# A change to a kernel

A Trainium2 kernel in raw Bass for eight cores. Each change is traced through the code before it is run; then its result is given, and at the end why.

## The inputs

From the reference program:

~~~python
kernel_name = 'mk_seq_preln_d1_jaxref_1024_1b8c1d'
def setup_inputs(seed: int = 0):
    np.random.seed(seed)
    _w = jnp.asarray
    def _L0_attn_setup():
        import jax, jax.numpy as jnp
        import numpy as np
        B, L, D, H = (2, 2048, 1024, 16)
        HD = D // H
        key = jax.random.key(seed)
        ks = jax.random.split(key, 5)
        s = 0.02
        return {'x': jax.random.normal(ks[0], (B, L, D), dtype=jnp.float32), 'Wqkv': jax.random.normal(ks[1], (D, 3 * D), dtype=jnp.float32) * s, 'bqkv': jnp.zeros((3 * D,), dtype=jnp.float32), 'Wproj': jax.random.normal(ks[2], (D, D), dtype=jnp.float32) * s, 'bproj': jnp.zeros((D,), dtype=jnp.float32)}
    _L0_attn_in = _L0_attn_setup()
    def _L0_ffn_setup():
        import jax, jax.numpy as jnp
        import numpy as np
        key = jax.random.key(seed)
        k1, k2, k3, k4, k5 = jax.random.split(key, 5)
        d_in, d_out, r = (1024, 1024, 32)
        x = jax.random.normal(k1, (8, 8192, d_in), dtype=jnp.float32)
        W = jax.random.normal(k2, (d_out, d_in), dtype=jnp.float32) * (1.0 / np.sqrt(d_in))
        b = jax.random.normal(k3, (d_out,), dtype=jnp.float32) * 0.01
        V_r = jax.random.normal(k4, (d_in, r), dtype=jnp.float32) * (1.0 / np.sqrt(d_in))
        C = jax.random.normal(k5, (d_out, r), dtype=jnp.float32) * (1.0 / np.sqrt(r))
        return {'x': x, 'W': W, 'b': b, 'V_r': V_r, 'C': C}
    _L0_ffn_in = _L0_ffn_setup()
    _d = {
        "L0_attn_x": _L0_attn_in["x"],
        "L0_attn_Wqkv": _L0_attn_in["Wqkv"],
        "L0_attn_bqkv": _L0_attn_in["bqkv"],
        "L0_attn_Wproj": _L0_attn_in["Wproj"],
        "L0_attn_bproj": _L0_attn_in["bproj"],
        "L0_ffn_W": _L0_ffn_in["W"],
        "L0_ffn_b": _L0_ffn_in["b"],
        "L0_ffn_V_r": _L0_ffn_in["V_r"],
        "L0_ffn_C": _L0_ffn_in["C"],
    }
    _x0 = _d["L0_attn_x"]
    _d["L0_attn_x"] = jax.random.normal(jax.random.fold_in(jax.random.key(seed), 1), (8, 2048, 1024), dtype=_x0.dtype)
    del _x0
    return _d
~~~

## The kernel

This version passes the check below.

~~~python
import numpy as np
import ml_dtypes
from contextlib import ExitStack
import concourse.bass as bass
import concourse.mybir as mybir
F32 = mybir.dt.float32
BF16 = mybir.dt.bfloat16
AF = mybir.ActivationFunctionType
ALU = mybir.AluOpType
bfdt = ml_dtypes.bfloat16
D = 1024
KC = 8
H = 16
NP = H // 2
NQ = H // 4
DMA16 = 16
P_BUFS = 6
class Queue:
    def __init__(self, engine):
        self.engine = engine
        self.passed = {}
    def wait_ge(self, sem, value):
        if value > self.passed.get(sem.name, 0):
            self.passed[sem.name] = value
            self.engine.wait_ge(sem, value)
class Work:
    def __init__(self):
        self.items = []
        self.end_of = {}
    def unit(self, kind, *args):
        if kind in ("XT", "HT", "VRT", "CT"):
            self.items.append((2.1, ("U", (kind, *args), 0, True)))
            self.end_of[(kind, *args)] = len(self.items)
        elif kind == "WE":
            self.items.append((3.5, ("U", (kind, *args), 0, True)))
            self.end_of[(kind, *args)] = len(self.items)
        else:
            self.part(0, kind, *args)
            self.part(1, kind, *args)
    def part(self, half, *unit):
        self.items.append((4.0, ("U", unit, half, half == 1)))
        self.end_of[unit] = len(self.items)
    def numbered(self):
        units = [step[1] for _, step in self.items if step[0] == "U" and step[3]]
        number = {u: n for n, u in enumerate(units)}
        self.items = [(cost, ("U", number[step[1]], *step[2:]) if step[0] == "U" else step) for cost, step in self.items]
        return units
    def side(self, *step):
        self.items.append((0.0, step))
def beside(T, G):
    w = Work()
    def ln_a(t):
        w.side("ST", t)
        w.side("RS", t)
    def ln_s(t):
        w.side("ST", t)
    def ln_r(t):
        w.side("RS", t)
    def ln_b(t):
        w.side("NR", t)
        if 7 <= t < T - 3:
            w.side("LD", t + 3)
    ln_a(0)
    ln_a(1)
    ln_b(0)
    w.unit("XT", 0)
    ln_a(2)
    ln_b(1)
    w.unit("XT", 1)
    ln_a(3)
    ln_b(2)
    w.unit("XT", 2)
    ln_b(3)
    w.part(0, "V", 0, 0, 0)
    w.unit("XT", 3)
    for t in range(1, 4):
        w.part(0, "V", 0, t, 0)
    ln_a(4)
    ln_a(5)
    ln_b(4)
    for t in range(4):
        w.part(1, "V", 0, t, 0)
    w.unit("XT", 4)
    ln_a(6)
    ln_b(5)
    w.unit("XT", 5)
    ln_a(7)
    ln_b(6)
    w.unit("V", 1, 0, 0)
    w.unit("XT", 6)
    ln_b(7)
    w.unit("V", 1, 1, 0)
    w.unit("XT", 7)
    w.unit("V", 1, 2, 0)
    w.unit("V", 1, 3, 0)
    for tb in range(2):
        for t in range(4):
            w.unit("V", tb, t, 1)
    w.side("TB")
    for p in range(2):
        w.unit("Q", 0, p)
        w.unit("K", 0, p)
    head = len(w.items)
    w.side("LD", 8)
    w.side("LD", 9)
    for p in range(2, NP):
        w.unit("Q", 0, p)
        w.unit("K", 0, p)
    for tb in range(1, G):
        nxt = 4 * (tb + 1)
        if tb == G - 1:
            w.unit("VRT")
            w.unit("CT")
        chains = [("V", tb, tt, half) for tt in range(4) for half in range(2)] if tb > 1 else []
        if tb < G - 1:
            chains += [(kind, tb, p) for p in range(NP) for kind in ("Q", "K")]
        else:
            chains += [("Q", tb, p) for p in range(NP)] + [("K", tb, p) for p in range(NP)]
        each = len(chains) // 4
        for k, chain in enumerate(chains):
            if nxt < T and k % each == 0:
                ln_s(nxt + k // each)
            if nxt < T and k % each == 1:
                ln_r(nxt + k // each)
            if nxt < T and k % each == 2:
                ln_b(nxt + k // each)
            if nxt < T and k % each == 3:
                w.unit("XT", nxt + k // each)
            w.unit(*chain)
            if chain == ("V", G - 1, 3, 1):
                w.side("LBP")
            if chain == ("Q", G - 1, 0):
                for t in range(T, T + 3):
                    w.side("LD", t)
            if chain == ("Q", G - 1, NP - 1):
                w.side("LWF")
            if chain == ("K", G - 1, NP - 1):
                w.side("LWP", 0)
                for t in range(T + 3, T + 5):
                    w.side("LD", t)
    for dc in range(KC):
        for oh in range(2):
            w.unit("WE", dc, oh)
            if 0 < 2 * dc + oh < KC:
                w.side("LWP", 2 * dc + oh)
    def stats(i):
        if i + 5 < T:
            w.side("LD", T + i + 5)
        if i + 3 < T:
            w.side("XB", i + 3, 0)
            w.side("XB", i + 3, 1)
        ln_s(T + i)
    def norm(i):
        w.side("NR", T + i)
        w.side("X2B", i, 0)
        w.side("X2B", i, 1)
    def ffn(i, half):
        w.unit("F", i, half)
        if half == 1:
            w.side("OUT", i)
    n = T - 2
    for i in range(3):
        w.side("XB", i, 0)
        w.side("XB", i, 1)
    w.unit("P", 0, 0)
    w.unit("P", 0, 1)
    stats(0)
    w.unit("P", 1, 0)
    ln_r(T)
    norm(0)
    w.unit("P", 1, 1)
    stats(1)
    w.unit("HT", 0)
    ln_r(T + 1)
    for i in range(2, n):
        w.unit("P", i, 0)
        norm(i - 1)
        w.unit("P", i, 1)
        stats(i)
        ffn(i - 2, 0)
        ln_r(T + i)
        w.unit("HT", i - 1)
        ffn(i - 2, 1)
    norm(n - 1)
    mid = len(w.items)
    ffn(n - 2, 0)
    w.unit("HT", n - 1)
    ffn(n - 2, 1)
    w.unit("P", n, 0)
    w.unit("P", n, 1)
    stats(n)
    ln_r(T + n)
    w.unit("P", n + 1, 0)
    norm(n)
    w.unit("P", n + 1, 1)
    stats(n + 1)
    ln_r(T + n + 1)
    ffn(n - 1, 0)
    w.unit("HT", n)
    norm(n + 1)
    ffn(n - 1, 1)
    ffn(n, 0)
    w.unit("HT", n + 1)
    ffn(n, 1)
    ffn(n + 1, 0)
    ffn(n + 1, 1)
    return w, head, mid
def schedule(T, G):
    w, head, mid = beside(T, G)
    units = w.numbered()
    B = T // 2
    batches = [(g, q, b) for g in range(B) for q in range(NQ) for b in range(g + 1)]
    place = {x: j for j, x in enumerate(batches)}
    weight = [sum(0.1 + 0.46 * (2 - max(0, ki - 2 * g)) + (0.3 if ki >= 2 * g else 0.0) for ki in (2 * b, 2 * b + 1))
              for g, q, b in batches]
    weight = [x + (0.3 if j > 1 and batches[j - 2][2] == batches[j - 2][0] else 0.0) for j, x in enumerate(weight)]
    done = [0.0]
    for cost, _ in w.items:
        done.append(done[-1] + cost)
    due = [(len(batches), mid)]
    for tb in range(G):
        for p in range(NP):
            if tb > 0 or p > 1:
                due.append((max(place[2 * tb, p // 2, 0] - 2, 0), w.end_of["Q", tb, p]))
                due.append((max(place[2 * tb, p // 2, 2 * tb] - 2, 0), w.end_of["K", tb, p]))
        if tb > 1:
            due.append((place[2 * tb, 0, 2 * tb] - 1, w.end_of["V", tb, 3, 1]))
    opens = {w.end_of["P", t, 0] - 2 + half: place[t // 2, NQ - 1, t // 2] + 3 for t in range(T - 2) for half in range(2)}
    steps = [step for _, step in w.items[:head]]
    at = head
    credit = 0.0
    first = {}
    n = 0
    for j, batch in enumerate(batches):
        g, q, b = batch
        first[batch] = n
        for ki in (2 * b, 2 * b + 1):
            steps.append(("S", n, g, q, ki))
            n += 1
        rate = 0.0
        for jd, upto in due:
            if jd >= j and upto > at:
                rate = max(rate, (done[upto] - done[at]) / sum(weight[j:jd + 1]))
        credit += rate * weight[j]
        while at < mid and opens.get(at, 0) <= j and (w.items[at][0] <= 2 * credit or j == len(batches) - 1):
            steps.append(w.items[at][1])
            credit -= w.items[at][0]
            at += 1
        if j > 0:
            g0, q0, b0 = batches[j - 1]
            for ki in (2 * b0, 2 * b0 + 1):
                steps.append(("PV", first[batches[j - 1]] + ki % 2, g0, q0, ki))
            if b0 == g0:
                steps.append(("NE", NQ * g0 + q0, g0, q0))
        if j > 1:
            g0, q0, b0 = batches[j - 2]
            if b0 == g0:
                steps.append(("NM", NQ * g0 + q0, g0, q0))
    assert at == mid
    g, q, b = batches[-1]
    for ki in (2 * b, 2 * b + 1):
        steps.append(("PV", first[batches[-1]] + ki % 2, g, q, ki))
    steps.append(("NE", NQ * g + q, g, q))
    steps.append(("NM", NQ * g + q, g, q))
    steps += [step for _, step in w.items[at:]]
    before_attention = sum(1 for s in steps[:head] if s[0] == "U" and s[3])
    after_attention = sum(1 for s in steps[:steps.index(("NE", NQ * g + q, g, q))] if s[0] == "U" and s[3])
    return steps, units, before_attention, after_attention
def build_nc(L):
    T = L // 128
    G = L // 512
    assert L % 512 == 0
    nc = bass.Bass("TRN2", target_bir_lowering=False)
    x_d = nc.dram_tensor("x", [L, D], F32, kind="ExternalInput")
    wqkv_d = nc.dram_tensor("wqkv", [D, 3 * D], F32, kind="ExternalInput")
    bqkv_d = nc.dram_tensor("bqkv", [3 * D], F32, kind="ExternalInput")
    wproj_d = nc.dram_tensor("wproj", [D, D], F32, kind="ExternalInput")
    bproj_d = nc.dram_tensor("bproj", [D], F32, kind="ExternalInput")
    wffn_d = nc.dram_tensor("wffn", [D, D], F32, kind="ExternalInput")
    bffn_d = nc.dram_tensor("bffn", [D], F32, kind="ExternalInput")
    vr_d = nc.dram_tensor("vr", [D, 32], F32, kind="ExternalInput")
    cmat_d = nc.dram_tensor("cmat", [D, 32], F32, kind="ExternalInput")
    identb_d = nc.dram_tensor("identb", [128, 128], BF16, kind="ExternalInput")
    identf_d = nc.dram_tensor("identf", [66, 66], F32, kind="ExternalInput")
    tri01_d = nc.dram_tensor("tri01", [128, 128], BF16, kind="ExternalInput")
    y_d = nc.dram_tensor("y", [L, D], F32, kind="ExternalOutput")
    x_t = x_d.rearrange("(a p) n -> a p n", p=128)
    y_t = y_d.rearrange("(a p) n -> a p n", p=128)
    steps, units, n_head, n_mid = schedule(T, G)
    number = {u: n for n, u in enumerate(units)}
    n_steps = sum(1 for s in steps if s[0] == "S")
    last_step = {NQ * s[2] + s[3]: s[1] for s in steps if s[0] == "S"}
    masked = {}
    for s in steps:
        if s[0] == "S" and s[4] >= 2 * s[2]:
            masked[s[1]] = len(masked) + 1
    by_act = [*range(2 * T - 2, 2 * T)]
    out_act = [("XT", t) for t in range(8)] + [("HT", t) for t in range(T - 2, T)]
    out_act += [("V", t // 4, t % 4, half) for t in range(8) for half in range(2)]
    xa_at = {t: i + 1 for i, t in enumerate(by_act)}
    nr_at = {t: i + 1 for i, t in enumerate(s[1] for s in steps if s[0] == "NR" and s[1] not in xa_at)}
    ua_at = {n: i + 1 for i, n in enumerate(sorted(number[u] for u in out_act))}
    ue_at = {n: i + 1 for i, n in enumerate(n for n in range(len(units)) if n not in ua_at)}
    st_at = {t: i + 1 for i, t in enumerate(s[1] for s in steps if s[0] == "ST")}
    def bank_of(n):
        if n < n_head or n >= n_mid:
            return n % 6
        return n % 2
    in_bank, last_in = [], {}
    for n in range(len(units)):
        in_bank.append(last_in.get(bank_of(n)))
        last_in[bank_of(n)] = n
    head_last = {bank_of(n): n for n in range(n_head)}
    with ExitStack() as ctx:
        E = ctx.enter_context
        wq = E(nc.sbuf_tensor("wq", [128, KC, D], BF16))
        wk = E(nc.sbuf_tensor("wk", [128, KC, D], BF16))
        wv = E(nc.sbuf_tensor("wv", [128, KC, D], BF16))
        k_fm = E(nc.sbuf_tensor("k_fm", [128, NP, L], BF16))
        qa = E(nc.sbuf_tensor("qa", [128, NP, L], BF16))
        v_sb = E(nc.sbuf_tensor("v_sb", [128, T, D], BF16))
        xnt = E(nc.sbuf_tensor("xnt", [128, 2, KC, 512], BF16))
        p_sb = E(nc.sbuf_tensor("p_sb", [128, P_BUFS, 4, 256], BF16))
        x_in = E(nc.sbuf_tensor("x_in", [128, 3, D], F32))
        xn_b = E(nc.sbuf_tensor("xn_b", [128, 2, D], BF16))
        bfn_bc = E(nc.sbuf_tensor("bfn_bc", [128, D], F32))
        bpj_bc = E(nc.sbuf_tensor("bpj_bc", [128, D], F32))
        o_sb = E(nc.sbuf_tensor("o_sb", [128, 2, 2, 256], F32))
        r_sb = E(nc.sbuf_tensor("r_sb", [128, 2, 256], F32))
        tri01 = E(nc.sbuf_tensor("tri01_sb", [128, 128], BF16))
        id_b = E(nc.sbuf_tensor("id_b", [128, 128], BF16))
        id_f = E(nc.sbuf_tensor("id_f", [66, 66], F32))
        ones = E(nc.sbuf_tensor("ones", [128, 32], BF16))
        bqkvT = E(nc.sbuf_tensor("bqkvT", [128, 24], F32))
        bqkv_sb = E(nc.sbuf_tensor("bqkv_sb", [24, 128], F32))
        stats = E(nc.sbuf_tensor("stats", [128, 4, 12], F32))
        mv = E(nc.sbuf_tensor("mv", [128, 4, 2], F32))
        ln_t = E(nc.sbuf_tensor("ln_t", [128, 4], F32))
        rstd = E(nc.sbuf_tensor("rstd", [128, 4], F32))
        negmr = E(nc.sbuf_tensor("negmr", [128, 4], F32))
        warm = E(nc.sbuf_tensor("warm", [128, 1], F32))
        eps_t = E(nc.sbuf_tensor("eps_t", [128, 1], F32))
        vr_st = E(nc.sbuf_tensor("vr_st", [128, KC, 32], BF16))
        c_st = E(nc.sbuf_tensor("c_st", [128, KC, 32], BF16))
        sc = E(nc.psum_tensor("sc", [128, 2, 2, 512], F32))
        pv_o = E(nc.psum_tensor("pv_o", [128, 2, 256], F32))
        pv_d = E(nc.psum_tensor("pv_d", [128, 256], F32))
        fb = E(nc.psum_tensor("fb", [128, 2, 512], F32))
        w_st = wq
        wproj = wk
        weff = wv
        x2 = wq.rearrange("p (a b) n -> p a (b n)", b=2)
        spare = xnt[:, 0, :, :].rearrange("p c n -> p (c n)")
        vrT = spare[0:32, 0:1024]
        cT = spare[0:32, 1024:2048]
        hT = spare[:, 2048:4096].rearrange("p (a c n) -> p a c n", a=2, c=KC)
        def x2_of(i):
            return x2[:, i % 4, :].bitcast(F32)
        d_idb = E(nc.semaphore("d_idb"))
        d_init = E(nc.semaphore("d_init"))
        d_x = [E(nc.semaphore(f"d_x{i}")) for i in range(7)]
        d_r = [E(nc.semaphore(f"d_r{i}")) for i in range(5)]
        d_y = [E(nc.semaphore(f"d_y{i}")) for i in range(4)]
        d_w = [E(nc.semaphore(f"d_w{i}")) for i in range(7)]
        d_bf = E(nc.semaphore("d_bf"))
        d_bp = E(nc.semaphore("d_bp"))
        d_vc = E(nc.semaphore("d_vc"))
        d_wf = E(nc.semaphore("d_wf"))
        d_wp = E(nc.semaphore("d_wp"))
        s_tb = E(nc.semaphore("s_tb"))
        s_u = E(nc.semaphore("s_u"))
        s_s = E(nc.semaphore("s_s"))
        s_pv = E(nc.semaphore("s_pv"))
        s_const = E(nc.semaphore("s_const"))
        s_stat = E(nc.semaphore("s_stat"))
        s_mv = E(nc.semaphore("s_mv"))
        s_nm = E(nc.semaphore("s_nm"))
        s_xn = E(nc.semaphore("s_xn"))
        s_ue = E(nc.semaphore("s_ue"))
        s_ua = E(nc.semaphore("s_ua"))
        s_xa = E(nc.semaphore("s_xa"))
        s_oe = E(nc.semaphore("s_oe"))
        s_on = E(nc.semaphore("s_on"))
        s_ao = E(nc.semaphore("s_ao"))
        s_ln = E(nc.semaphore("s_ln"))
        s_rstd = E(nc.semaphore("s_rstd"))
        s_exp = E(nc.semaphore("s_exp"))
        s_ld = E(nc.semaphore("s_ld"))
        s_rd = E(nc.semaphore("s_rd"))
        s_mask = E(nc.semaphore("s_mask"))
        s_xb = E(nc.semaphore("s_xb"))
        s_x2b = E(nc.semaphore("s_x2b"))
        block = E(nc.Block())
        def bank(n):
            b = bank_of(n)
            return fb[:, b, :] if b < 2 else sc[:, (b - 2) // 2, (b - 2) % 2, :]
        def bank_bf(n):
            return bank(n).bitcast(BF16)
        def x_use(n):
            return n if n < 3 else n - 4
        def x_tile(n):
            if n >= T:
                i = (n - T) % 5
                return x_in[:, i, :] if i < 3 else xnt[:, 1, 4 * i - 12:4 * i - 8, :].rearrange("p c n -> p (c n)").bitcast(F32)
            if 3 <= n < 7:
                return k_fm[:, 10 - n, :].bitcast(F32)
            return x_in[:, x_use(n) % 3, :]
        def x_sem(n):
            if n >= T:
                return d_r[(n - T) % 5]
            return d_x[n] if 3 <= n < 7 else d_x[x_use(n) % 3]
        def x_landed(n):
            if n >= T:
                return DMA16 * ((n - T) // 5 + 1)
            return DMA16 if 3 <= n < 7 else DMA16 * (x_use(n) // 3 + 1)
        def xn_of(t):
            return v_sb[:, 8 + t, :] if t < 8 else xn_b[:, t % 2, :]
        def freed(n):
            return (s_ua, ua_at[n]) if n in ua_at else (s_ue, ue_at[n])
        def evacuated(*unit):
            return freed(number[unit])
        def turned(t):
            return ("XT", t) if t < T else ("HT", t - T)
        def normed(t):
            return (s_xa, xa_at[t]) if t in xa_at else (s_xn, nr_at[t])
        def sync_program(e):
            sy = Queue(e)
            e.dma_start(out=id_b[:], in_=identb_d.ap()).then_inc(d_idb, DMA16)
            for n in range(4):
                e.dma_start(out=x_tile(n), in_=x_t[n]).then_inc(x_sem(n), DMA16)
            sy.wait_ge(d_w[0], DMA16)
            sy.wait_ge(*normed(0))
            for n in range(4, 8):
                e.dma_start(out=x_tile(n), in_=x_t[n]).then_inc(x_sem(n), DMA16)
            e.dma_start(out=id_f[:], in_=identf_d.ap()).then_inc(d_init, DMA16)
            e.dma_start(out=tri01[:], in_=tri01_d.ap()).then_inc(d_init, DMA16)
            e.dma_start(out=bqkv_sb[0:16, :], in_=bqkv_d.rearrange("(a b) -> a b", b=128)[0:16, :]).then_inc(d_init, DMA16)
            bv_r = bqkv_d.rearrange("(a b) -> a b", a=3)[2].rearrange("(q h d i) -> d q h i", h=4, d=2, i=32)
            for d in range(2):
                e.dma_start(out=bqkv_sb[16 + 4 * d:20 + 4 * d, :].rearrange("q (h i) -> q h i", h=4), in_=bv_r[d]).then_inc(d_init, DMA16)
            for s in steps:
                if s[0] == "LD":
                    n = s[1]
                    if n == 8:
                        sy.wait_ge(d_w[6], DMA16)
                    if n < T:
                        k = x_use(n) - 3
                        sy.wait_ge(*normed(k if k < 3 else k + 4))
                    elif n < T + 3:
                        sy.wait_ge(*normed(n - 3))
                    elif n < T + 5:
                        sy.wait_ge(s_u, number["K", G - 1, NP - 1] + 1)
                    else:
                        sy.wait_ge(*evacuated("P", n - 5 - T, 1))
                    e.dma_start(out=x_tile(n), in_=x_t[n % T]).then_inc(x_sem(n), DMA16)
                elif s[0] == "LBP":
                    e.dma_start(out=bfn_bc[:], in_=bffn_d.rearrange("(a b) -> a b", a=1).broadcast_to((128, D))).then_inc(d_bf, DMA16)
                    e.dma_start(out=bpj_bc[:], in_=bproj_d.rearrange("(a b) -> a b", a=1).broadcast_to((128, D))).then_inc(d_bp, DMA16)
                elif s[0] == "OUT":
                    i = s[1]
                    sy.wait_ge(*evacuated("F", i, 1))
                    e.dma_start(out=y_t[i], in_=x2_of(i)).then_inc(d_y[i % 4], DMA16)
            for i in range(4):
                sy.wait_ge(d_y[i], DMA16 * (T // 4))
        def pool_program(e):
            po = Queue(e)
            wqkv_r = wqkv_d.rearrange("(c p) n -> p c n", p=128)
            po.wait_ge(d_x[0], DMA16)
            for i in range(2):
                e.dma_start(out=wv[:, 4 * i:4 * i + 4, 0:512],
                            in_=wqkv_r[:, 4 * i:4 * i + 4, 2 * D:2 * D + 512]).then_inc(d_w[i], DMA16)
            po.wait_ge(x_sem(5), x_landed(5))
            for i, (dst, col, half) in enumerate([(wv, 2, 1), (wq, 0, 0), (wk, 1, 0), (wq, 0, 1), (wk, 1, 1)]):
                e.dma_start(out=dst[:, :, 512 * half:512 * half + 512],
                            in_=wqkv_r[:, :, D * col + 512 * half:D * col + 512 * half + 512]).then_inc(d_w[2 + i], DMA16)
            e.dma_start(out=vr_st[:], in_=vr_d.rearrange("(c p) n -> p c n", p=128)).then_inc(d_vc, DMA16)
            e.dma_start(out=c_st[:], in_=cmat_d.rearrange("(c p) n -> p c n", p=128)).then_inc(d_vc, DMA16)
            for s in steps:
                if s[0] == "S" and s[1] in masked:
                    _, n, g, q, ki = s
                    off = 128 * (ki - 2 * g)
                    part = p_sb[:, n % P_BUFS, :, off:off + 128]
                    po.wait_ge(d_init, 5 * DMA16)
                    po.wait_ge(s_exp, n + 1)
                    e.tensor_tensor(part, part, tri01[:].unsqueeze(1).broadcast_to((128, 4, 128)), ALU.mult).then_inc(s_mask, 1)
                elif s[0] == "LWF":
                    po.wait_ge(s_u, number["Q", G - 1, NP - 1] + 1)
                    e.dma_start(out=w_st[:], in_=wffn_d.rearrange("(r p) n -> p r n", p=128)).then_inc(d_wf, DMA16)
                elif s[0] == "LWP":
                    po.wait_ge(s_u, number["K", G - 1, NP - 1] + 1)
                    c = s[1]
                    e.dma_start(out=wproj[:, c, :], in_=wproj_d.rearrange("(q h d i) n -> q d h i n", h=4, d=2, i=32)[c // 2, c % 2]).then_inc(d_wp, DMA16)
                elif s[0] == "XB":
                    n = T + s[1]
                    cols = slice(512 * s[2], 512 * s[2] + 512)
                    po.wait_ge(d_bp, DMA16)
                    po.wait_ge(x_sem(n), x_landed(n))
                    e.tensor_tensor(x_tile(n)[:, cols], x_tile(n)[:, cols], bpj_bc[:, cols], ALU.add).then_inc(s_xb, 1)
                elif s[0] == "X2B":
                    i = s[1]
                    cols = slice(512 * s[2], 512 * s[2] + 512)
                    po.wait_ge(d_bf, DMA16)
                    po.wait_ge(*normed(T + i))
                    e.tensor_tensor(x2_of(i)[:, cols], x2_of(i)[:, cols], bfn_bc[:, cols], ALU.add).then_inc(s_x2b, 1)
        def tensor_program(e):
            pe = Queue(e)
            def chain(n, part, lhsT, rhs):
                for kc in range(4 * part, 4 * part + 4):
                    if n_head <= n < n_mid:
                        for c in range(0, 128, 32):
                            i = e.matmul(bank(n)[c:c + 32, :], lhsT(kc)[:, c:c + 32], rhs(kc), start=(kc == 0),
                                         stop=(kc == KC - 1), tile_position=(0, c), skip_group_check=True)
                    else:
                        i = e.matmul(bank(n), lhsT(kc), rhs(kc), start=(kc == 0), stop=(kc == KC - 1))
                if part == 1:
                    i.then_inc(s_u, 1)
            for s in steps:
                if s[0] == "TB":
                    pe.wait_ge(d_init, 5 * DMA16)
                    e.transpose(pv_o[0:128, 0, 0:24], bqkv_sb[0:24, 0:128], id_f[0:24, 0:24]).then_inc(s_tb, 1)
                elif s[0] == "U":
                    _, n, part, _ = s
                    kind, *a = units[n]
                    if part == 0 and in_bank[n] is not None:
                        pe.wait_ge(*freed(in_bank[n]))
                    if part == 0 and n >= n_mid and bank_of(n) >= 2:
                        pe.wait_ge(s_exp, n_steps)
                    if kind == "XT":
                        t = a[0]
                        pe.wait_ge(d_idb, DMA16)
                        pe.wait_ge(*normed(t))
                        for c in range(KC):
                            i = e.transpose(bank_bf(n)[:, c * 128:(c + 1) * 128], xn_of(t)[:, c * 128:(c + 1) * 128], id_b[:])
                        i.then_inc(s_u, 1)
                    elif kind == "V":
                        tb, tt, half = a
                        pe.wait_ge(d_w[part if half == 0 else 2], DMA16)
                        pe.wait_ge(*freed(number["XT", 4 * tb + tt]))
                        chain(n, part, lambda kc: xnt[:, tb % 2, kc, tt * 128:(tt + 1) * 128],
                              lambda kc: wv[:, kc, half * 512:(half + 1) * 512])
                    elif kind in ("Q", "K"):
                        tb, p = a
                        pe.wait_ge(d_w[3 + (kind == "K") + 2 * (p // 4)], DMA16)
                        pe.wait_ge(*freed(number["XT", 4 * tb + 3]))
                        src = wq if kind == "Q" else wk
                        chain(n, part, lambda kc: src[:, kc, p * 128:(p + 1) * 128], lambda kc: xnt[:, tb % 2, kc, :])
                    elif kind in ("VRT", "CT"):
                        src = vr_st if kind == "VRT" else c_st
                        pe.wait_ge(d_vc, 2 * DMA16)
                        for c in range(KC):
                            i = e.transpose(bank_bf(n)[0:32, c * 128:(c + 1) * 128], src[:, c, :], id_b[:])
                        i.then_inc(s_u, 1)
                    elif kind == "WE":
                        dc, oh = a
                        pe.wait_ge(d_wf, DMA16)
                        pe.wait_ge(*evacuated("CT"))
                        e.matmul(bank(n), vrT[:, dc * 128:(dc + 1) * 128], cT[:, oh * 512:(oh + 1) * 512], start=True, stop=False)
                        for j in range(4):
                            i = e.matmul(bank(n)[:, j * 128:(j + 1) * 128], w_st[:, 4 * oh + j, dc * 128:(dc + 1) * 128], id_b[:],
                                         start=False, stop=(j == 3))
                        i.then_inc(s_u, 1)
                    elif kind == "P":
                        t, half = a
                        pe.wait_ge(d_wp, KC * DMA16)
                        pe.wait_ge(s_ao, NQ * (t // 2 + 1))
                        chain(n, part, lambda kc: qa[:, kc, t * 128:(t + 1) * 128], lambda kc: wproj[:, kc, half * 512:(half + 1) * 512])
                    elif kind == "HT":
                        t = a[0]
                        pe.wait_ge(*normed(T + t))
                        for c in range(KC):
                            i = e.transpose(bank_bf(n)[:, c * 128:(c + 1) * 128], xn_of(T + t)[:, c * 128:(c + 1) * 128], id_b[:])
                        i.then_inc(s_u, 1)
                    elif kind == "F":
                        t, half = a
                        pe.wait_ge(*freed(number["HT", t]))
                        pe.wait_ge(*evacuated("WE", KC - 1, 1))
                        chain(n, part, lambda kc: hT[:, t % 2, kc, :], lambda kc: weff[:, kc, half * 512:(half + 1) * 512])
                elif s[0] == "S":
                    _, n, g, q, ki = s
                    off = 128 * max(0, ki - 2 * g)
                    for p in (2 * q, 2 * q + 1):
                        pe.wait_ge(*evacuated("Q", g // 2, p))
                        pe.wait_ge(*evacuated("K", ki // 4, p))
                    if n < 2:
                        for bk in (2 + 2 * n, 3 + 2 * n):
                            pe.wait_ge(*freed(head_last[bk]))
                    else:
                        pe.wait_ge(s_exp, n - 1)
                    for pp in range(2):
                        for hd in range(2):
                            i = e.matmul(sc[:, n % 2, hd, 256 * pp + off:256 * pp + 256],
                                         k_fm[64 * hd:64 * hd + 64, 2 * q + pp, ki * 128:(ki + 1) * 128],
                                         qa[64 * hd:64 * hd + 64, 2 * q + pp, g * 256 + off:(g + 1) * 256], start=True, stop=True,
                                         tile_position=(64 * hd, 0), skip_group_check=True)
                    i.then_inc(s_s, 1)
                elif s[0] == "PV":
                    _, n, g, q, ki = s
                    off = 128 * max(0, ki - 2 * g)
                    m = NQ * g + q
                    pe.wait_ge(s_exp, n + 1)
                    if n in masked:
                        pe.wait_ge(s_mask, masked[n])
                    pe.wait_ge(*evacuated("V", ki // 4, ki % 4, q // 2))
                    if ki == 0:
                        pe.wait_ge(s_const, 3)
                        if m > 0:
                            pe.wait_ge(s_oe, m)
                    for d in range(2):
                        for h in range(4):
                            e.matmul(pv_o[32 * h:32 * h + 32, d, off:256], v_sb[:, ki, 256 * q + 64 * h + 32 * d:256 * q + 64 * h + 32 * d + 32],
                                     p_sb[:, n % P_BUFS, 2 * (h % 2) + h // 2, off:256], start=(ki == 0 and d == 0),
                                     stop=(ki == 2 * g + 1), tile_position=(0, 32 * h), skip_group_check=True)
                    if ki == 0 and m > 0:
                        pe.wait_ge(s_ld, m)
                    for h in range(4):
                        i = e.matmul(pv_d[32 * h:32 * h + 32, off:256], ones[:],
                                     p_sb[:, n % P_BUFS, 2 * (h % 2) + h // 2, off:256], start=(ki == 0), stop=(ki == 2 * g + 1),
                                     tile_position=(0, 32 * h), skip_group_check=True)
                    i.then_inc(s_pv, 1)
        def vector_program(e):
            dv = Queue(e)
            e.memset(eps_t[:], 1e-5).then_inc(s_const, 1)
            e.memset(ones[:], 1.0).then_inc(s_const, 1)
            for s in steps:
                if s[0] == "TB":
                    dv.wait_ge(s_tb, 1)
                    e.tensor_copy(bqkvT[:], pv_o[0:128, 0, 0:24]).then_inc(s_const, 1)
                elif s[0] == "ST":
                    t = s[1]
                    b = t % 4
                    k = st_at[t]
                    if t < T:
                        src = x_tile(t)
                        dv.wait_ge(x_sem(t), x_landed(t))
                    else:
                        src = x2_of(t - T)
                        dv.wait_ge(*evacuated("P", t - T, 1))
                    if t >= 4:
                        dv.wait_ge(s_mv, st_at[t - 4])
                    e.bn_stats(stats[:, b, 0:6], src[:, 0:512]).then_inc(s_stat, 1)
                    e.bn_stats(stats[:, b, 6:12], src[:, 512:1024]).then_inc(s_stat, 1)
                    dv.wait_ge(s_stat, 2 * k)
                    if t >= 4:
                        dv.wait_ge(*normed(t - 4))
                    e.bn_aggr(mv[:, b, :], stats[:, b, :]).then_inc(s_mv, 1)
                elif s[0] == "NR":
                    t = s[1]
                    b = t % 4
                    src = x_tile(t) if t < T else x2_of(t - T)
                    dv.wait_ge(s_mv, st_at[t])
                    dv.wait_ge(s_rstd, st_at[t])
                    if t in xa_at:
                        e.tensor_scalar(negmr[:, b:b + 1], mv[:, b, 0:1], rstd[:, b:b + 1], -1.0, ALU.mult, ALU.mult).then_inc(s_nm, 1)
                    else:
                        if t >= 10:
                            dv.wait_ge(s_u, number[turned(t - 2)] + 1)
                        e.tensor_scalar(xn_of(t), src, mv[:, b, 0:1], rstd[:, b:b + 1], ALU.subtract, ALU.mult).then_inc(s_xn, 1)
                elif s[0] == "NE":
                    m = s[1]
                    dv.wait_ge(s_pv, last_step[m] + 1)
                    if m > 1:
                        dv.wait_ge(s_ao, m - 1)
                    e.tensor_copy(o_sb[:, m % 2, :, :], pv_o[:]).then_inc(s_oe, 1)
                elif s[0] == "NM":
                    _, m, g, q = s
                    o = o_sb[:, m % 2, :, :]
                    dv.wait_ge(s_oe, m + 1)
                    dv.wait_ge(s_rd, m + 1)
                    e.tensor_tensor(o, o, r_sb[:, m % 2, :].unsqueeze(1).broadcast_to((128, 2, 256)), ALU.mult).then_inc(s_on, 1)
                    dv.wait_ge(s_on, m + 1)
                    e.tensor_tensor(qa[:, 2 * q:2 * q + 2, g * 256:(g + 1) * 256], o,
                                    bqkvT[:, 16 + q:24:4].unsqueeze(2).broadcast_to((128, 2, 256)), ALU.add).then_inc(s_ao, 1)
                elif s[0] == "U" and s[3] and s[1] not in ua_at:
                    n = s[1]
                    kind, *a = units[n]
                    dv.wait_ge(s_u, n + 1)
                    if kind == "XT":
                        t = a[0]
                        tb = t // 4
                        if tb >= 2:
                            dv.wait_ge(s_u, number["K", tb - 2, NP - 1] + 1)
                        e.tensor_copy(xnt[:, tb % 2, :, (t % 4) * 128:(t % 4 + 1) * 128],
                                      bank_bf(n).rearrange("p (c n) -> p c n", c=KC)).then_inc(s_ue, 1)
                    elif kind == "V":
                        tb, tt, half = a
                        e.tensor_copy(v_sb[:, 4 * tb + tt, half * 512:(half + 1) * 512], bank(n)).then_inc(s_ue, 1)
                    elif kind in ("Q", "K"):
                        tb, p = a
                        dst = qa if kind == "Q" else k_fm
                        c = p if kind == "Q" else NP + p
                        dv.wait_ge(s_const, 3)
                        e.tensor_scalar(dst[:, p, tb * 512:(tb + 1) * 512], bank(n), bqkvT[:, c:c + 1], None, ALU.add).then_inc(s_ue, 1)
                    elif kind in ("VRT", "CT"):
                        e.tensor_copy(vrT if kind == "VRT" else cT, bank_bf(n)[0:32, :]).then_inc(s_ue, 1)
                    elif kind == "WE":
                        dc, oh = a
                        e.tensor_copy(weff[:, dc, oh * 512:(oh + 1) * 512], bank(n)).then_inc(s_ue, 1)
                    elif kind == "P":
                        t, half = a
                        dv.wait_ge(s_xb, 2 * t + half + 1)
                        if t >= 4:
                            dv.wait_ge(d_y[t % 4], DMA16 * (t // 4))
                        e.tensor_tensor(x2_of(t)[:, half * 512:(half + 1) * 512], bank(n),
                                        x_tile(T + t)[:, half * 512:(half + 1) * 512], ALU.add).then_inc(s_ue, 1)
                    elif kind == "HT":
                        t = a[0]
                        if t >= 2:
                            dv.wait_ge(s_u, number["F", t - 2, 1] + 1)
                        e.tensor_copy(hT[:, t % 2, :, :], bank_bf(n).rearrange("p (c n) -> p c n", c=KC)).then_inc(s_ue, 1)
                    elif kind == "F":
                        t, half = a
                        part = x2_of(t)[:, half * 512:(half + 1) * 512]
                        dv.wait_ge(s_x2b, 2 * t + half + 1)
                        e.tensor_tensor(part, bank(n), part, ALU.add).then_inc(s_ue, 1)
        def scalar_program(e):
            ac = Queue(e)
            ac.wait_ge(s_const, 1)
            e.activation(warm[:], eps_t[:], AF.Ln, bias=0.0, scale=1.0)
            for s in steps:
                if s[0] == "RS":
                    t = s[1]
                    b = t % 4
                    ac.wait_ge(s_const, 1)
                    ac.wait_ge(s_mv, st_at[t])
                    if t >= 4:
                        ac.wait_ge(*normed(t - 4))
                    e.activation(ln_t[:, b:b + 1], mv[:, b, 1:2], AF.Ln, bias=eps_t[:], scale=1.0).then_inc(s_ln, 1)
                    ac.wait_ge(s_ln, st_at[t])
                    e.activation(rstd[:, b:b + 1], ln_t[:, b:b + 1], AF.Exp, bias=0.0, scale=-0.5).then_inc(s_rstd, 1)
                elif s[0] == "NR" and s[1] in xa_at:
                    t = s[1]
                    b = t % 4
                    ac.wait_ge(s_nm, xa_at[t])
                    ac.wait_ge(s_u, number[turned(t - 2)] + 1)
                    e.activation(xn_of(t), x2_of(t - T), AF.Identity, bias=negmr[:, b:b + 1], scale=rstd[:, b:b + 1]).then_inc(s_xa, 1)
                elif s[0] == "U" and s[3] and s[1] in ua_at:
                    n = s[1]
                    kind, *a = units[n]
                    t = a[0]
                    ac.wait_ge(s_u, n + 1)
                    if kind == "V":
                        tb, tt, half = a
                        e.activation(v_sb[:, 4 * tb + tt, half * 512:(half + 1) * 512], bank(n), AF.Copy).then_inc(s_ua, 1)
                        continue
                    if kind == "XT":
                        dst = xnt[:, t // 4 % 2, :, (t % 4) * 128:(t % 4 + 1) * 128]
                    else:
                        ac.wait_ge(s_u, number["F", t - 2, 1] + 1)
                        dst = hT[:, t % 2, :, :]
                    e.activation(dst, bank_bf(n).rearrange("p (c n) -> p c n", c=KC), AF.Copy).then_inc(s_ua, 1)
                elif s[0] == "S":
                    _, n, g, q, ki = s
                    off = 128 * max(0, ki - 2 * g)
                    ac.wait_ge(s_s, n + 1)
                    if n >= P_BUFS:
                        ac.wait_ge(s_pv, n - P_BUFS + 1)
                    e.activation(p_sb[:, n % P_BUFS, :, off:256],
                                 sc[:, n % 2, :, :].rearrange("p b (h c) -> p (b h) c", h=2)[:, :, off:256], AF.Exp, bias=0.0, scale=0.125).then_inc(s_exp, 1)
                elif s[0] == "NE":
                    m = s[1]
                    ac.wait_ge(s_pv, last_step[m] + 1)
                    if m > 1:
                        ac.wait_ge(s_ao, m - 1)
                    e.activation(r_sb[:, m % 2, :], pv_d[:], AF.Ln, bias=0.0, scale=1.0).then_inc(s_ld, 1)
                    ac.wait_ge(s_ld, m + 1)
                    e.activation(r_sb[:, m % 2, :], r_sb[:, m % 2, :], AF.Exp, bias=0.0, scale=-1.0).then_inc(s_rd, 1)
        block.sync(sync_program)
        block.gpsimd(pool_program)
        block.tensor(tensor_program)
        block.vector(vector_program)
        block.scalar(scalar_program)
    return nc
_NC_CACHE = {}
def _get_nc(L):
    if L not in _NC_CACHE:
        _NC_CACHE[L] = build_nc(L)
    return _NC_CACHE[L]
def _consts():
    i, j = np.meshgrid(np.arange(128), np.arange(128), indexing="ij")
    tri01 = np.where(i <= j, np.float32(1.0), np.float32(0.0)).astype(bfdt)
    return {
        "identb": np.eye(128, dtype=np.float32).astype(bfdt),
        "identf": np.eye(66, dtype=np.float32),
        "tri01": tri01,
    }
def make_in_maps(x, Wqkv, bqkv, Wproj, bproj, W, b, V_r, C):
    shared = {
        "wqkv": np.ascontiguousarray(np.asarray(Wqkv, dtype=np.float32)),
        "bqkv": np.ascontiguousarray(np.asarray(bqkv, dtype=np.float32)),
        "wproj": np.ascontiguousarray(np.asarray(Wproj, dtype=np.float32)),
        "bproj": np.ascontiguousarray(np.asarray(bproj, dtype=np.float32)),
        "wffn": np.ascontiguousarray(np.asarray(W, dtype=np.float32)),
        "bffn": np.ascontiguousarray(np.asarray(b, dtype=np.float32)),
        "vr": np.ascontiguousarray(np.asarray(V_r, dtype=np.float32)),
        "cmat": np.ascontiguousarray(np.asarray(C, dtype=np.float32)),
        **_consts(),
    }
    return [dict(shared, x=np.ascontiguousarray(x[bi])) for bi in range(x.shape[0])]
def kernel(L0_attn_x, L0_attn_Wqkv, L0_attn_bqkv, L0_attn_Wproj, L0_attn_bproj,
           L0_ffn_W, L0_ffn_b, L0_ffn_V_r, L0_ffn_C):
    from concourse.bass_utils import run_bass_kernel_spmd
    x = np.ascontiguousarray(np.asarray(L0_attn_x, dtype=np.float32))
    B, L, _ = x.shape
    nc = _get_nc(L)
    in_maps = make_in_maps(x, L0_attn_Wqkv, L0_attn_bqkv, L0_attn_Wproj, L0_attn_bproj,
                           L0_ffn_W, L0_ffn_b, L0_ffn_V_r, L0_ffn_C)
    res = run_bass_kernel_spmd(nc, in_maps, core_ids=list(range(B)))
    return np.stack([np.asarray(res.results[bi]["y"]) for bi in range(B)], axis=0)
~~~

## The check

Each version is built for the chip and then run in the instruction-level simulator with its race detector on. The run must end, and the outputs must be finite and agree with the reference within bounds. A version can fail by a data race, a semaphore race, a deadlock, NaN or inf, wrong values, a read of memory that it has not written, or a refusal by the build. The simulator fills memory that was never written with NaN and refuses most reads of bytes that still belong to an earlier tile. The race detector takes semaphore waits and drains, with what follows from them, as order. Queue order serves between TensorE's matmuls and transposes, except in the row-tile case below; on another engine it does not order a compute instruction's write after an earlier compute instruction's read, whatever the distance. It also counts as data races, when nothing orders them, two engines on one PSUM bank and 32-partition quadrant, reads included; two matmuls from different row tiles of one tiling mode into one bank and quadrant; and two Pool instructions in which different Q7 cores both read or both write the same 16 partitions, the cores being counted from each operand's start partition. A wait on an engine's compute instruction covers its earlier compute instructions. Most reads of SBUF or PSUM bytes last written under another tensor's name are refused, padding included.

## Change 1, to the kernel above

~~~diff
--- before.py
+++ after.py
@@ -115,7 +115,7 @@
         if tb < G - 1:
             chains += [(kind, tb, p) for p in range(NP) for kind in ("Q", "K")]
         else:
-            chains += [("Q", tb, p) for p in range(NP)] + [("K", tb, p) for p in range(NP)]
+            chains = [("Q", tb, p) for p in range(NP)] + chains + [("K", tb, p) for p in range(NP)]
         each = len(chains) // 4
         for k, chain in enumerate(chains):
             if nxt < T and k % each == 0:
@@ -134,15 +134,19 @@
                     w.side("LD", t)
             if chain == ("Q", G - 1, NP - 1):
                 w.side("LWF")
+            if chain[:2] == ("K", G - 1):
+                p = chain[2]
+                if 3 <= p < 7:
+                    w.side("LWP", 0, 2 * p - 6)
+                    w.side("LWP", 0, 2 * p - 5)
+                if p >= 4:
+                    w.unit("WE", 2 * p - 8, 0)
+                    if p < 6:
+                        w.side("XB", 0, p % 2)
+                    w.unit("WE", 2 * p - 7, 0)
             if chain == ("K", G - 1, NP - 1):
-                w.side("LWP", 0)
                 for t in range(T + 3, T + 5):
                     w.side("LD", t)
-    for dc in range(KC):
-        for oh in range(2):
-            w.unit("WE", dc, oh)
-            if 0 < 2 * dc + oh < KC:
-                w.side("LWP", 2 * dc + oh)
     def stats(i):
         if i + 5 < T:
             w.side("LD", T + i + 5)
@@ -159,21 +163,30 @@
         if half == 1:
             w.side("OUT", i)
     n = T - 2
-    for i in range(3):
-        w.side("XB", i, 0)
-        w.side("XB", i, 1)
-    w.unit("P", 0, 0)
+    for i in range(2):
+        for c in range(4 * i, 4 * i + 4):
+            w.side("LWP", 1, c)
+        w.unit("P", i, 0)
+        w.side("XB", 1, i)
+        w.unit("WE", 2 * i, 1)
+        w.unit("WE", 2 * i + 1, 1)
     w.unit("P", 0, 1)
+    w.side("XB", 2, 0)
     stats(0)
-    w.unit("P", 1, 0)
+    w.unit("WE", 4, 1)
+    w.unit("WE", 5, 1)
     ln_r(T)
+    w.unit("P", 1, 1)
+    w.side("XB", 2, 1)
     norm(0)
-    w.unit("P", 1, 1)
+    w.unit("WE", 6, 1)
+    w.unit("WE", 7, 1)
+    w.unit("HT", 0)
     stats(1)
-    w.unit("HT", 0)
-    ln_r(T + 1)
     for i in range(2, n):
         w.unit("P", i, 0)
+        if i == 2:
+            ln_r(T + 1)
         norm(i - 1)
         w.unit("P", i, 1)
         stats(i)
@@ -366,7 +379,7 @@
         d_bp = E(nc.semaphore("d_bp"))
         d_vc = E(nc.semaphore("d_vc"))
         d_wf = E(nc.semaphore("d_wf"))
-        d_wp = E(nc.semaphore("d_wp"))
+        d_wp = [E(nc.semaphore(f"d_wp{i}")) for i in range(2)]
         s_tb = E(nc.semaphore("s_tb"))
         s_u = E(nc.semaphore("s_u"))
         s_s = E(nc.semaphore("s_s"))
@@ -487,9 +500,11 @@
                     po.wait_ge(s_u, number["Q", G - 1, NP - 1] + 1)
                     e.dma_start(out=w_st[:], in_=wffn_d.rearrange("(r p) n -> p r n", p=128)).then_inc(d_wf, DMA16)
                 elif s[0] == "LWP":
-                    po.wait_ge(s_u, number["K", G - 1, NP - 1] + 1)
-                    c = s[1]
-                    e.dma_start(out=wproj[:, c, :], in_=wproj_d.rearrange("(q h d i) n -> q d h i n", h=4, d=2, i=32)[c // 2, c % 2]).then_inc(d_wp, DMA16)
+                    _, half, c = s
+                    cols = slice(512 * half, 512 * half + 512)
+                    po.wait_ge(s_u, number["K", G - 1, 4 * half + 3] + 1)
+                    e.dma_start(out=wproj[:, c, cols],
+                                in_=wproj_d.rearrange("(q h d i) n -> q d h i n", h=4, d=2, i=32)[c // 2, c % 2][:, :, cols]).then_inc(d_wp[half], DMA16)
                 elif s[0] == "XB":
                     n = T + s[1]
                     cols = slice(512 * s[2], 512 * s[2] + 512)
@@ -561,7 +576,7 @@
                         i.then_inc(s_u, 1)
                     elif kind == "P":
                         t, half = a
-                        pe.wait_ge(d_wp, KC * DMA16)
+                        pe.wait_ge(d_wp[half], KC * DMA16)
                         pe.wait_ge(s_ao, NQ * (t // 2 + 1))
                         chain(n, part, lambda kc: qa[:, kc, t * 128:(t + 1) * 128], lambda kc: wproj[:, kc, half * 512:(half + 1) * 512])
                     elif kind == "HT":
~~~

### Trace

1. The hunks, in order, with L=2048, so T=16, G=4, B=8, n=14.
 - `chains` for tb=3 becomes Q(8), V(8), K(8). This moves the reads of wq and wv and the LD, LBP and LWF side steps.
 - In the K(3,p) stream: LWP half 0 for p=3..6, WE(.,0) for p=4..7, XB(0,0) and XB(0,1) at p=4,5. The old WE/LWP loop is gone.
 - The prologue of the projection: LWP half 1, P, WE(.,1), XB(1,.), XB(2,.), `stats`, `norm`, HT(0) in a new order. `ln_r(T + 1)` moves after P(2,0).
 - `d_wp` becomes two semaphores. LWP takes a column half and waits on K(3,4*half+3). P waits `d_wp[half]`.

2. Does Q first harm any buffer? LWF writes w_st = wq after `number["Q", G - 1, NP - 1] + 1`, which covers every Q. V(3) reads wv, and weff = wv is first written by the WE(0,0) copy after its own s_u; every V(3) precedes it on the TensorE queue. VRT and CT land in xnt slot 0, last read by the tb=2 chains, all issued earlier on TensorE. Slot 1 is refilled by LD 19 and 20 only after K(3,7). These orders hold.

3. Does LWP overwrite a live wk? K(3,p) reads columns p*128 to p*128+127. Half 0 is columns 0..511, that is p=0..3, and LWP half 0 waits for K(3,3). Half 1 waits for K(3,7). The pairs at p=3,4,5,6 are c=0,1 / 2,3 / 4,5 / 6,7; half 1 gets c=0..3 and 4..7. Each `d_wp` reaches 8*16=128, which P waits for in full. P(0,1) comes after both half-1 groups. The source slice is [4,32,512] against [128,512], the old form with half the columns, still a cast from the Pool queue. Closed by `po.wait_ge(s_u, number["K", G - 1, 4 * half + 3] + 1)`, and for P's reads by `pe.wait_ge(d_wp[half], KC * DMA16)`.

4. Does x2 overwrite w_st early? x2_of(i) is wq rows 2i and 2i+1. WE(.,0) reads rows 0..3; WE(.,1) reads rows 4..7. P(0) and P(1) write rows 0..3, after all WE(.,0), the last being at p=7. P(2) writes rows 4,5 after WE(7,1), and P(3) rows 6,7 later still. The vector copy of P waits `s_u, n + 1`, and matmuls finish in program order, so the earlier reads are covered. F waits for `evacuated("WE", KC - 1, 1)`, still the last WE in order.

5. Statistics: ST order 16, 17, 18 and RS order 16, 17, 18 agree with `st_at`. ST 17 follows P(1,1). RS 17 precedes NR 17 in the steps. NR 16 and NR 17 wait for XT 14 and XT 15. No count moves out of step here.

6. s_xb is a plain counter: the copy of P(t,half) waits `dv.wait_ge(s_xb, 2 * t + half + 1)`. That needs the Pool order (0,0),(0,1),(1,0),(1,1),(2,0),(2,1),(3,0),(3,1). The order by hand:
 - K(3,4): XB(0,0) makes 1. K(3,5): XB(0,1) makes 2.
 - The loop `w.side("XB", 1, i)`: 3 and 4.
 - After P(0,1): `w.side("XB", 2, 0)` makes 5.
 - Then `stats(0)`, whose body has `w.side("XB", i + 3, 0)` and `w.side("XB", i + 3, 1)`: XB(3,0) makes 6, XB(3,1) makes 7.
 - After P(1,1): `w.side("XB", 2, 1)` makes 8.
 The old code ran XB for i=0..2 before `stats(0)`, so this order is new.

7. Consequence: P(2,1) waits s_xb >= 6. XB(3,0) meets that. The copy reads `x_tile(T + t)[:, 512:1024]` of x_in slot 2, and XB(2,1) reads and writes exactly those bytes on Pool two instructions later. P(2,0) waits 5, correct; P(3,1) waits 8, too late to help P(2,1), since it follows on the same queue.

8. Could another path order XB(2,1) before the copy of P(2,1)? Pool signals by s_xb, s_x2b, s_mask and its DMAs. s_x2b is first awaited at F(0,0), after P(2,1). The LWP DMAs were issued before XB(2,1). The remaining path is a mask issued after XB(2,1), whose PV on TensorE precedes P(2,1); the copy's s_u wait would then carry it.

9. Placement under `schedule`: masks occur in diagonal batches, places 83 (g=5, q=3) and 90 (g=6, q=0). The middle items cost 96 (tb 0), 136.4, 200.4 and 224.2, then 53 to XB(2,1): cumulative 710. P(2,1) ends at about 735; the total to mid is about 1128. The batch weights sum to about 308. The early dues push out the first 96 by j=1; afterwards the mid due dominates at about 3.4 per unit of weight. Cumulative 710 falls at weight about 185, j about 85; 735 at about 192, j about 88. The mask of j=83 is on Pool before XB(2,1); that of j=90 has its PV at j=91, after P(2,1). So no mask lies between, with a margin of a couple of batches in this estimate.

10. Later traffic on the slot: LD 23 refills it after `evacuated("P", 2, 1)`, a wait that does not cover XB(2,1) either. XB(3,.) itself waits for its landed tile, so no hang follows.

11. Deadlock check: each new wait names something earlier in the step order (K(3,3), K(3,7), LD 16 to 20, LBP before the K stream). The V(3) due, place[6,0,6]-1=89, is met ahead of time, since V(3) is through by cumulative 565.

12. Weighing: buffers, weight halves and semaphores hold, but the s_xb sequence is permuted, so vector reads x_in slot 2, columns 512..1023, with no order against Pool's XB(2,1). Only the estimated placement of masks could hide it, and it does not appear to. A data race is forecast; wrong values would only come behind it.

Verdict before the run: it fails with a data race (chance of passing: 5 in 100).

### Result

The version failed with a data race.

~~~text
RaceCondition: Single-core race (core 0)
READ(x_in) without proper synchronization with prior op WRITE(x_in) which is Pool instruction #86, but this READ is only synchronized with Pool instructions through #84.
Prior Instruction I-288 :  PL TensorTensor out=[dt.float32@x_in_set+2560:[[3072, 128], [1, 512]]] in=[dt.float32@x_in_set+2560:[[3072, 128], [1, 512]], dt.float32@bpj_bc_set+512:[[1024, 128], [1, 512]]] op=AluOpType.add  update:S[s_xb]++1
Current Instruction I-10974 : DVE TensorTensor out=[dt.float32@wq_set+2560:[[4096, 128], [1, 512]]] in=[dt.float32@fb_set:[[1024, 128], [1, 512]], dt.float32@x_in_set+2560:[[3072, 128], [1, 512]]] op=AluOpType.add  update:S[s_ue]++1
~~~

## Trying a fix

Steps 6 and 7 found this. Pool #86 is XB(2,1), writing x_in+2560 (slot 2, columns 512..1023); the vector read waits `s_xb` >= 6, which is only #84, XB(3,0). XB(2,1) must be issued sixth, before `stats(0)` issues XB(3,.).

~~~diff
--- before.py
+++ after.py
@@ -173,4 +173,5 @@
     w.unit("P", 0, 1)
     w.side("XB", 2, 0)
+    w.side("XB", 2, 1)
     stats(0)
     w.unit("WE", 4, 1)
@@ -178,5 +179,4 @@
     ln_r(T)
     w.unit("P", 1, 1)
-    w.side("XB", 2, 1)
     norm(0)
     w.unit("WE", 6, 1)
~~~

The XB order becomes (2,0), (2,1), (3,0), (3,1), so `s_xb` again reaches 2t+half+1 exactly with XB(t,half), and the refill by LD 23 is covered as well. The moved step costs 0.0, so the placement of the units stays the same. XB(2,1) needs only LD 18 and LBP, both earlier. The remaining risk is a later fault that the race hid; the x2, weight and load orders recount cleanly. Chance of passing: 90 in 100.

The patched version passed the check.

The run confirms that the reported race is gone and that no later fault was hidden behind it; the patched version was not run on a chip. The patch cures the fault: sixth place in the Pool order again belongs to XB(2,1), which P(2,1) awaits, with no added wait. It gives up only the late place of that one addition, after P(1,1); the rest of the change stands.

## Why change 1 failed

`s_xb` is a plain count, so a threshold names a position in the Pool order and not a tile: each consumer is right only while the addition it needs comes no later than that position, unless another wait orders it. That rule comes from the code, together with the check's ordering rule. In the original kernel the `for i in range(3)` loop put all six early XB steps before `stats(0)`.

The Trainium skill's architecture overview calls unsynchronised concurrent access to one memory a real hazard, so a chip is exposed too. The printed `bproj` is all zeros, so the reported overlap would give wrong values only with a nonzero bias or a disturbed read. The overlap of step 10 needs neither: a late XB(2,1) could write old bytes over those of LD 23.

The trace in hindsight. The forecast was right, by the true cause. Steps 6 and 7 decided it, and their counts and bytes hold.

Step 9 rested on an estimate of where the masks fall. The result settles the doubt it served: no later Pool increment ordered XB(2,1) before the read. Step 10's further overlap, LD 23 against XB(2,1), was not reported; the patched version lacks it, since P(2,1) now waits for XB(2,1).

To carry over. When a change moves producer steps that share one counting semaphore, list their new issue order on the engine including items hidden in helpers such as `stats(0)`. Then check that the item each consumer needs comes no later than its threshold, or is ordered before it by another wait.
